# A change to a kernel

A Trainium2 kernel in raw Bass. Each change is traced through the code before it is run; then its result is given, and at the end why.

## The inputs

The reference program's inputs, by name, type and shape:

~~~text
x: float32 [4, 256, 128]
ctx_1024: float32 [4, 1601, 128]
L0_xattn_Wq: float32 [128, 128]
L0_xattn_bq: float32 [128]
L0_xattn_Wk: float32 [128, 128]
L0_xattn_bk: float32 [128]
L0_xattn_Wv: float32 [128, 128]
L0_xattn_bv: float32 [128]
L0_xattn_Wo: float32 [128, 128]
L0_xattn_bo: float32 [128]
L0_ffn_Wr: float32 [8, 128]
L0_ffn_W1: float32 [8, 128, 512]
L0_ffn_b1: float32 [8, 512]
L0_ffn_Wo: float32 [512, 128]
L0_ffn_bo: float32 [128]
L0_ffn_gamma: float32 [128]
L0_ffn_beta: float32 [128]
~~~

## The kernel

This version passes the check below. Parts that the changes do not touch are left out, as marked.

~~~python
from contextlib import ExitStack
import numpy as np
import concourse.bass as bass
from concourse import mybir
F32 = mybir.dt.float32
BF16 = mybir.dt.bfloat16
I32 = mybir.dt.int32
ALU = mybir.AluOpType
ACT = mybir.ActivationFunctionType
AX = mybir.AxisListType
P = 128
B, L, D = 4, 256, 128
NK = 1601
H, DH = 16, 8
TOPK = NK // 2
NI, NE = 512, 8
KC = 13
KR = NK - (KC - 1) * P
QT = L // P
G = 2 * QT
NG = B * H * QT // G
NT = B * H * QT
RING = 4
CUT = 1024
PART = DH * 3
# ... lines 26 to 32 left out
SLOPE = 1.0 / (2 * NK * 0.4)
STIFF = 600.0
BISECT = 48
# ... lines 36 to 42 stand in the diff
    with ExitStack() as es:
        def sb(name, shape, dt=F32):
            return es.enter_context(nc.sbuf_tensor(name, shape, dt))
        def sem(name):
            return es.enter_context(nc.semaphore(name))
        k_parts = nc.dram_tensor("k_parts", [B * H * PART, NK], BF16).ap()
        q_parts = [nc.dram_tensor(f"q_parts{g}", [B * H * PART, L], BF16).ap() for g in range(3)]
        heads_T = nc.dram_tensor("heads_T", [B * H * DH, L], F32).ap()
# ... lines 51 to 54 left out
        kst_flat = sb("kst", [P, 4 * NK], BF16)
        kst = kst_flat[:].rearrange("p (a k) -> p a k", a=4)
        qst = sb("qst", [P, 4, L], BF16)
        PT = [sb(f"PT{i}", [P, KC, L]) for i in range(2)]
        V_all = sb("V_all", [P, KC, B * D])
# ... lines 60 to 70 left out
        bad = sb("bad", [P, G])
        bad2 = sb("bad2", [P, G])
        badf = sb("badf", [1, 1])
        badi = sb("badi", [1, G + 1], I32)
# ... lines 75 to 84 left out
        Z = sb("Z", [P, NT])
# ... lines 86 to 99 left out
        ident = sb("ident", [P, P])
        heads1 = sb("heads1", [P, H])
        ranks = sb("ranks", [P, NV - 1])
        firsts = sb("firsts", [P, NE])
        ones = sb("ones", [P, 1])
        wo = sb("wo", [P, D])
        wr = sb("wr", [P, NE])
        bqc, bkc = sb("bqc", [P, 1]), sb("bkc", [P, 1])
        bob, bfb, gab, beb = (sb(n, [P, D]) for n in ("bob", "bfb", "gab", "beb"))
        eps5, eps12 = sb("eps5", [P, 1]), sb("eps12", [P, 1])
        ps = es.enter_context(nc.psum_tensor("ps", [P, 8, 512], F32))
        psf = ps[:].rearrange("p a b -> p (a b)")
        used = [0]
        def carve(n, dt=F32):
            a = S[:, used[0]:used[0] + n]
            used[0] += n
            if dt == BF16:
                a = a.bitcast(BF16)
            return a
# ... lines 119 to 133 left out
        nkrow = carve(D)
        cov = carve(D)
        mb = carve(H)
        kb = carve(1)
        zq = carve(L)
        var = carve(QT * H).rearrange("p (t h) -> p t h", t=QT)
        sig = carve(QT * H).rearrange("p (t h) -> p t h", t=QT)
        stats = carve(QT * 6).rearrange("p (t s) -> p t s", t=QT)
# ... lines 142 to 184 stand in the diff
        s_ppe = sem("s_ppe")
        s_pdve = sem("s_pdve")
# ... lines 187 to 196 left out
        s_badc = sem("s_badc")
        s_sel = sem("s_sel")
        s_exp = sem("s_exp")
        s_p = sem("s_p")
# ... lines 201 to 203 left out
        s_cb = sem("s_cb")
        s_vst = sem("s_vst")
# ... lines 206 to 212 stand in the diff
        s_epb = sem("s_epb")
        s_exb = sem("s_exb")
        s_hq = sem("s_hq")
        s_hn = sem("s_hn")
        s_hb = sem("s_hb")
        s_hc = sem("s_hc")
# ... lines 219 to 224 left out
        s_xc = sem("s_xc")
# ... lines 226 to 228 left out
        s_oc = sem("s_oc")
        s_mk = sem("s_mk")
        s_xm = sem("s_xm")
        s_xu = sem("s_xu")
        s_gl = sem("s_gl")
        s_dn = sem("s_dn")
        s_ads = sem("s_ads")
        s_st2 = sem("s_st2")
        s_sd2 = sem("s_sd2")
        s_fin = sem("s_fin")
# ... lines 239 to 245 stand in the diff
            return bass.ds(t, n)
        def steps(eng, run):
            def stages(s):
                return [0 <= s - i < NG for i in range(5)] + [s + 1 < NG]
            for s in range(4):
                run(s, stages(s))
            with eng.Fori(4, NG - 1) as s:
# ... lines 253 to 257 left out
        def _(sp):
# ... lines 259 to 261 left out
            for dst, src in consts:
                sp.dma_start(dst[:, :], src).then_inc(s_const, 16)
            for dst, src in ((bvb, bv), (bob, bo), (bfb, bf), (gab, gamma), (beb, beta)):
                sp.dma_start(dst[:, :], src.rearrange("(a d) -> a d", a=1).broadcast_to([P, D])).then_inc(s_const, 16)
            sp.wait_ge(s_cset, 1)
            full = (KC - 1) * P
            with sp.Fori(0, B) as b:
                sp.wait_ge(s_pdve, b * NDV)
                sp.dma_start(cT, ctxT[bass.ds(b * D, D), :]).then_inc(s_pin, 16)
                sp.dma_start(cx[:, 0:KC - 1, 0:D],
                             ctx[bass.ds(b * NK, full), :].rearrange("(c p) d -> p c d", p=P)).then_inc(s_pin, 16)
                sp.dma_start(cx[0:KR, KC - 1, 0:D], ctx[bass.ds(b * NK + full, KR), :]).then_inc(s_pin, 16)
                sp.dma_start(xin, x[bass.ds(b * L, L), :].rearrange("(t p) d -> p t d", p=P)).then_inc(s_pin, 16)
                sp.wait_ge(s_pdve, b * NDV + 5)
                for g in range(3):
                    dst = q_parts[g][bass.ds(b * H * PART, H * PART), :].rearrange("(r j) q -> r j q", j=3)
                    for j in range(3):
                        sp.dma_start(dst[:, j, :], qp[g]).then_inc(s_pout, 16)
                sp.wait_ge(s_pdve, b * NDV + 10)
                dst = k_parts[bass.ds(b * H * PART, H * PART), :].rearrange("(r j) k -> r j k", j=3)
                for j in range(3):
                    sp.dma_start(dst[:, j, :], kp[j]).then_inc(s_pout, 16)
            sp.wait_ge(s_pout, B * 12 * 16)
            def stacked(s):
                if not isinstance(s, int) or s >= 2:
                    sp.wait_ge(s_sc, 2 * G * (s - 1))
                if not isinstance(s, int) or s >= 1:
                    sp.wait_ge(s_stk, 96 * s)
                slot = s % 2 * 2
                for g in range(3):
                    sp.dma_start(kst[32 * g:32 * g + PART, bass.ds(slot, 2), :],
                                 k_parts[bass.ds(s * 2 * PART, 2 * PART), :]
                                 .rearrange("(a r) k -> r a k", a=2)).then_inc(s_stk, 16)
                    sp.dma_start(qst[32 * g:32 * g + PART, bass.ds(slot, 2), :],
                                 q_parts[g][bass.ds(s * 2 * PART, 2 * PART), :]
# ... lines 297 to 324 stand in the diff
                    sp.dma_start(heads_T[bass.ds((s - 4) * 2 * DH + DH, DH), :], osb[1][:]).then_inc(s_aw[1], 16)
                if on[3]:
                    sp.wait_ge(s_ao, 2 * (s - 3) + 1)
                    sp.dma_start(heads_T[bass.ds((s - 3) * 2 * DH, DH), :], osb[0][:]).then_inc(s_aw[0], 16)
# ... lines 329 to 340 stand in the diff
            pool.memset(qst[:], 0.0)
            pool.memset(ones[:], 1.0)
# ... lines 343 to 345 left out
            pool.memset(c_aim[:], float(NK - 2 * (TOPK - AIM)))
# ... lines 347 to 392 left out
            def lay_v(g, a):
# ... lines 394 to 397 left out
                pool.tensor_copy(vst[a][0:KR, KC - 1, :],
                                 V_all[0:KR, KC - 1, bass.ds(g * 2 * DH + a * DH, DH)]).then_inc(s_vst, 1)
            pool.wait_ge(s_pdve, B * NDV)
            def run(s, on):
# ... lines 402 to 408 left out
                        for h in range(2):
                            correct(s - 1, r, h)
# ... lines 411 to 431 stand in the diff
                act.wait_ge(s_pst, b + 1)
                act.activation(rstd, agg[:, :, 1], ACT.Sqrt, bias=eps5[:]).then_inc(s_pact, 1)
                act.wait_ge(s_pdve, b * NDV)
                act.wait_ge(s_ppe, b * NPE + 2)
                act.activation(kf, psf[:, 0:NK], ACT.Identity, bias=bkc[:]).then_inc(s_pact, 1)
                act.wait_ge(s_ppe, b * NPE + 4)
                act.activation(xnT, ps[:, 4, 0:L], ACT.Copy).then_inc(s_pact, 1)
                act.wait_ge(s_pdve, b * NDV + 8)
                act.activation(sig, var, ACT.Sqrt).then_inc(s_pact, 1)
            act.wait_ge(s_pdve, B * NDV)
            def count(g, r, k):
# ... lines 443 to 447 left out
                elif k % 2 == 0:
                    act.wait_ge(s_thr[r], 2 * g + k // 2 + 1)
                    act.activation(a_wait[:, k // 2:k // 2 + 1], ones[:], ACT.Copy)
# ... lines 451 to 460 left out
            def copy_b(g, k):
                act.wait_ge(s_tb, g * G + k + 1)
                q = slice(k % 2 * P, k % 2 * P + P)
                act.activation(PT[k // 2][:, 8:12, q], ps[:, 4, :].rearrange("p (c q) -> p c q", c=4), ACT.Copy)
                act.activation(PT[k // 2][0:KR, 12, q], ps[0:KR, 5, 0:P], ACT.Copy).then_inc(s_cb, 1)
            def head_out(g, a):
                act.wait_ge(s_av, 2 * g + a + 1)
                if not isinstance(g, int) or g >= 1:
                    act.wait_ge(s_aw[a], 16 * g)
# ... lines 470 to 502 stand in the diff
                        count(s - 1, k, 0)
                        count(s - 1, k, 1)
# ... lines 505 to 525 left out
                        count(s - 1, k, 3)
# ... lines 527 to 542 stand in the diff
            pe.wait_ge(s_cset, 1)
            with pe.Fori(0, B) as b:
# ... lines 545 to 547 left out
                vps = psf[:, 4 * 512:4 * 512 + KC * P].rearrange("p (c d) -> p c d", c=KC)
                for c in range(KC):
                    m = P if c < KC - 1 else KR
                    mm = pe.matmul(vps[0:m, c, :], cT[:, c * P:c * P + m], wv, start=True, stop=True)
                mm.then_inc(s_ppe, 1)
                for c in range(4):
                    n = min(512, NK - 512 * c)
                    mm = pe.matmul(ps[:, c, 0:n], wk, cT[:, 512 * c:512 * c + n], start=True, stop=True)
                mm.then_inc(s_ppe, 1)
                pe.wait_ge(s_pdve, b * NDV + 2)
                for c in range(KC):
                    m = P if c < KC - 1 else KR
                    mm = pe.matmul(ps[:, 6, 0:D + 1], cx[0:m, c, 0:D], cx[0:m, c, :],
                                   start=(c == 0), stop=(c == KC - 1))
                mm.then_inc(s_ppe, 1)
                for t in range(QT):
                    mm = pe.transpose(ps[:, 4, t * P:t * P + P], xn[:, t, :], ident[:])
                mm.then_inc(s_ppe, 1)
# ... lines 566 to 571 left out
                pe.matmul(ps[:, 5, 0:L], wq, xnT, start=True, stop=True).then_inc(s_ppe, 1)
# ... lines 573 to 577 left out
                pe.matmul(ps[:, 4, 0:L], cov, qf, start=True, stop=True).then_inc(s_ppe, 1)
                pe.wait_ge(s_pdve, b * NDV + 7)
                for t in range(QT):
                    pe.matmul(ps[:, 7, t * 32:t * 32 + H], zq[:, t * P:t * P + P], heads1[:], start=True, stop=True)
                    mm = pe.matmul(ps[:, 7, t * 32 + H:t * 32 + 2 * H], qf[:, t * P:t * P + P], mb,
                                   start=True, stop=True)
                mm.then_inc(s_ppe, 1)
            pe.wait_ge(s_pdve, B * NDV)
            def transposes_a(g, k):
                t = g * G + k
                pe.wait_ge(s_p, t + 1)
                if not isinstance(g, int) or g * G + k >= 1:
                    pe.wait_ge(s_cb, t)
                for c in range(8):
                    mm = pe.transpose(ps[:, 4 + c // 4, c % 4 * P:c % 4 * P + P],
                                      E[k % 2][:, c * P:c * P + P], ident[:])
                mm.then_inc(s_ta, 1)
            def transposes_b(g, k):
                t = g * G + k
                pe.wait_ge(s_ca, t + 1)
                for c in range(8, KC):
                    m = P if c < KC - 1 else KR
                    mm = pe.transpose(ps[0:m, 4 + (c - 8) // 4, c % 4 * P:c % 4 * P + P],
                                      E[k % 2][:, c * P:c * P + m], ident[:])
                mm.then_inc(s_tb, 1)
            def head(g, a):
                pe.wait_ge(s_cb, g * G + 2 * a + 2)
                pe.wait_ge(s_ca, g * G + 2 * a + 2)
                pe.wait_ge(s_vst, 2 * g + a + 1)
                if not isinstance(g, int) or 2 * g + a >= 1:
                    pe.wait_ge(s_ao, 2 * g + a)
                for c in range(KC):
                    m = P if c < KC - 1 else KR
                    mm = pe.matmul(ps[0:DH, 6, 0:L], vst[a][0:m, c, :], PT[a][0:m, c, :],
                                   start=(c == 0), stop=(c == KC - 1))
                mm.then_inc(s_av, 1)
            def scores(s, k):
# ... lines 615 to 617 left out
                for piece in range(2):
                    if not isinstance(s, int) or s * G + k >= 1:
                        pe.wait_ge(s_ev, 2 * G * s + 2 * k - 1 + piece)
                    a, e = (0, CUT) if piece == 0 else (CUT, NK)
                    while a < e:
                        n = min(512, e - a)
                        mm = pe.matmul(psf[:, a:a + n], qst[:, bass.ds(slot, 1), k % 2 * P:k % 2 * P + P]
                                       .rearrange("p a q -> p (a q)"),
                                       kst[:, bass.ds(slot, 1), a:a + n].rearrange("p a k -> p (a k)"),
                                       start=True, stop=True)
# ... lines 628 to 716 stand in the diff
                    if on[0] and k < G - 1:
# ... lines 718 to 726 left out
                    if k == 3 and on[3]:
# ... lines 728 to 753 stand in the diff
            dve.wait_ge(s_cset, 1)
            def parts(src, res, out3):
                dve.tensor_copy(out3[0], src)
                dve.drain()
                dve.tensor_tensor(res, src, out3[0], ALU.subtract)
# ... lines 759 to 764 left out
            with dve.Fori(0, B) as b:
# ... lines 766 to 784 left out
                dve.tensor_tensor(V_all[0:KR, KC - 1, bass.ds(b * D, D)], vps[0:KR, KC - 1, :],
                                  bvb[0:KR, :], ALU.add).then_inc(s_pdve, 1)
                dve.wait_ge(s_ppe, o + 3)
                dve.tensor_scalar(gram, ps[:, 6, 0:D + 1], 1.0 / NK, None, ALU.mult).then_inc(s_pdve, 1)
# ... lines 789 to 803 left out
                dve.tensor_tensor(zq, ps[:, 4, 0:L], qf, ALU.mult).then_inc(s_pdve, 1)
                dve.wait_ge(s_ppe, o + 9)
                st = ps[:, 7, 0:QT * 32].rearrange("p (t s) -> p t s", t=QT)
                dve.tensor_scalar(var, st[:, :, 0:H], 0.0, None, ALU.max).then_inc(s_pdve, 1)
# ... lines 808 to 828 left out
            def settle(g):
                c = col(g * G, G)
                n = NV - 1
                for i in range(3):
                    src = cand if i == 0 else cand2
# ... lines 834 to 867 left out
                dve.tensor_tensor(bad[:], bad[:], nxt[:], ALU.add).then_inc(s_badr, 1)
# ... lines 869 to 902 left out
            def break_tie(g, k, above, under):
# ... lines 904 to 912 left out
                dve.tensor_tensor_scan(y[:], y[:], y[:], 0.0, ALU.add, ALU.add)
# ... lines 914 to 918 left out
                dve.tensor_tensor(sc, sc, y[:], ALU.add)
# ... lines 920 to 967 stand in the diff
                dve.tensor_tensor(eone[h], elog[h], top1, ALU.is_equal).then_inc(s_one, 1)
            def tokens(h, e):
                if h * NE + e >= 2:
# ... lines 971 to 1006 stand in the diff
                        t = s * G + k
                        for piece in range(2):
                            a, n = (0, CUT) if piece == 0 else (CUT, NK - CUT)
                            dve.wait_ge(s_sc, 2 * t + piece + 1)
                            dve.tensor_scalar(S_at(s % RING, k, a, n), psf[:, a:a + n], shift[:, col(t)], None,
                                              ALU.add, ALU.max, accum_out=mx[:, k, piece:piece + 1]
# ... lines 1013 to 1017 left out
                    if on[3]:
# ... lines 1019 to 1021 left out
                        dve.scalar_tensor_tensor(e, S_at(g % RING, k), thr[:, col(g * G + k)], e,
# ... lines 1023 to 1029 stand in the diff
                    dve.drain()
                    dve.tensor_scalar(nmax[:, col(s * G, G)], nmax[:, col(s * G, G)], -1.0, None, ALU.mult)
# ... lines 1032 to 1039 stand in the diff
                    rows = dve.value_load(badi[0:1, G:G + 1], min_val=0, max_val=G * MOST)
                    with dve.If(rows > 0):
                        with dve.Fori(0, G) as k:
                            mine = dve.value_load(badi[0:1, bass.ds(k, 1)], min_val=0, max_val=MOST)
# ... lines 1044 to 1046 left out
                            with dve.Else():
                                with dve.If(mine > 0):
                                    dve.tensor_copy(lo[:], thr[:, col(g * G + k)])
                                    dve.tensor_copy(hi[:], thr[:, col(g * G + k)])
                                    dve.drain()
# ... lines 1052 to 1075 stand in the diff
    nc = bacc.Bacc("TRN2", target_bir_lowering=False, num_devices=1)
    a = {k: np.asarray(v) for k, v in inputs.items()}
    head_of = np.arange(P) // DH
    arrays = {
        "x": a["x"].reshape(B * L, D),
        "ctx": a["ctx_1024"].reshape(B * NK, D),
        "ctxT": a["ctx_1024"].transpose(0, 2, 1).reshape(B * D, NK),
        "WqT": a["L0_xattn_Wq"].T, "bq": a["L0_xattn_bq"],
# ... lines 1084 to 1093 left out
        "firsts": np.tile(np.arange(NE, 0, -1, dtype=np.float32), (P, 1)),
# ... lines 1095 to 1104 left out
~~~

## The check

Each version is built for the chip and then run in the instruction-level simulator with its race detector on. The run must end, and the outputs must be finite and agree with the reference within bounds. A version can fail by a data race, a semaphore race, a deadlock, NaN or inf, wrong values, a read of memory that it has not written, or a refusal by the build. The simulator fills memory that was never written with NaN and refuses most reads of bytes that still belong to an earlier tile.

## Change 1, to the kernel above

~~~diff
--- before.py
+++ after.py
@@ -36,7 +36,6 @@
 BIG = 1e30
 LOST = 1024.0
 MOST = P * (int(LOST) + 1)
-HT = B * QT // 2
 QSCALE = float(1.0 / np.sqrt(DH))
 def build(nc, x, ctx, ctxT, WqT, bq, WkT, bk, WvT, bv, WoT, bo, WrT, W1, b1, Wf, bf, gamma, beta,
           ident_in, blocks_in, heads_in, ranks_in, firsts_in, picks_in, out):
@@ -142,43 +141,43 @@
         agg = carve(QT * 2).rearrange("p (t s) -> p t s", t=QT)
         rstd = carve(QT)
         assert used[0] <= RING * G * NK
+        T = QT * P
         def carve_from(slot):
             used[0] = slot * G * NK
-        def halves(n=HT * P):
-            return [carve(n) for _ in range(2)]
-        def tiles(arr, n=HT):
-            return [a.rearrange("p (t d) -> p t d", t=n) for a in arr]
+        def each(n, m=B):
+            return [carve(n) for _ in range(m)]
+        def tiles(arr):
+            return [a.rearrange("p (t d) -> p t d", t=QT) for a in arr]
         carve_from(0)
-        ecT, ecn, ecnT, xb, x1, xn2 = (halves() for _ in range(6))
-        rz = halves(HT * H)
-        est, eag = tiles(halves(HT * 6)), tiles(halves(HT * 2))
-        estd = halves(HT)
+        xb = each(T)
+        ecT, ecn, ecnT, x1, xn2, xnT2 = (each(T, 2) for _ in range(6))
+        xm = each(T, 2)
+        rz, estd, emx = each(QT * H), each(QT), each(QT)
+        est, eag, elog, eone = (tiles(each(QT * n)) for n in (6, 2, NE, NE))
+        b1s = carve(NI)
         assert used[0] <= G * NK
         carve_from(1)
-        w1s = carve(NE * NI).rearrange("p (e n) -> p e n", e=NE)
+        for a in (ecT, ecn, ecnT, x1, xn2, xnT2):
+            a += each(T, 2)
         wfs = carve(NI // P * D).rearrange("p (c d) -> p c d", c=NI // P)
-        b1s = carve(NI)
-        xnT2 = halves()
-        elog, eone = tiles(halves(HT * NE)), tiles(halves(HT * NE))
-        emx = halves(HT)
+        hT = [carve(NI * QT).rearrange("p (c q) -> p c q", c=NI // P) for _ in range(2)]
         assert used[0] <= 2 * G * NK
         carve_from(2)
-        xm = [carve(HT * P) for _ in range(2)]
-        hT = [carve(NI // P * HT * P).rearrange("p (c q) -> p c q", c=NI // P)]
+        hT += [carve(NI * QT).rearrange("p (c q) -> p c q", c=NI // P) for _ in range(2)]
+        xnb, x1b, ey = (each(T) for _ in range(3))
         assert used[0] <= 3 * G * NK
-        carve_from(3)
-        hT += [carve(NI // P * HT * P).rearrange("p (c q) -> p c q", c=NI // P)]
-        xnb, x1b, ey = (halves() for _ in range(3))
-        assert used[0] <= 4 * G * NK
+        assert NE + (NE + 2) // 3 < KC and NI == 4 * P and B == 4
+        def w1_at(e, c):
+            return (V_all[:, e, c * P:c * P + P] if c < 3 else
+                    V_all[:, NE + e // 3, e % 3 * P:e % 3 * P + P])
         kfree = kst_flat[:].bitcast(F32)
         picks = kfree[0:NE, 0:NE * P]
-        oneT = [kfree[0:NE, NE * P + h * HT * P:NE * P + (h + 1) * HT * P] for h in range(2)]
-        kfree_b = kst_flat[:]
-        used_b = 2 * (NE * P + 2 * HT * P)
-        picks_b = kfree_b[0:NE, used_b:used_b + NE * P]
+        oneT = [kfree[0:NE, NE * P + b * T:NE * P + b * T + T] for b in range(B)]
+        used_b = 2 * (NE * P + B * T)
+        picks_b = kst_flat[0:NE, used_b:used_b + NE * P]
         used_b += NE * P
-        oneT_b = [kfree_b[0:NE, used_b + h * HT * P:used_b + (h + 1) * HT * P] for h in range(2)]
-        assert used_b + 2 * HT * P <= 4 * NK
+        oneT_b = [kst_flat[0:NE, used_b + b * T:used_b + b * T + T] for b in range(B)]
+        assert used_b + B * T <= 4 * NK
         s_const = sem("s_const")
         s_cset = sem("s_cset")
         s_pin = sem("s_pin")
@@ -206,7 +205,7 @@
         s_av = sem("s_av")
         s_ao = sem("s_ao")
         s_aw = [sem(f"s_aw{a}") for a in range(2)]
-        s_ein = [sem(f"s_ein{h}") for h in range(2)]
+        s_ein = [sem(f"s_ein{h}") for h in range(B)]
         s_ex = sem("s_ex")
         s_ew = sem("s_ew")
         s_epk = sem("s_epk")
@@ -239,7 +238,15 @@
         s_out = sem("s_out")
         NCONST = 17
         NPE, NDV, NAC = 9, 10, 4
-        UP1 = [4, 5, 6, 0]
+        ps_bad = ps[0:1, 7, 0:G]
+        CHAIN = [2, 3, 2, 5]
+        def ps_chain(b):
+            return ps[:, CHAIN[b], 0:T]
+        def ps_up(b, c):
+            return ps[:, b % 2 * 2 + c // 2, c % 2 * T:c % 2 * T + T]
+        def ps_down(b):
+            return ps[:, b % 2 * 2, 0:T]
+        ps_mask = ps[:, 7, 0:T]
         def S_at(slot, k, a=0, n=NK):
             return S[:, bass.ds((slot * G + k) * NK + a, n)]
         def col(t, n=1):
@@ -297,28 +304,33 @@
                                  .rearrange("(a r) k -> r a k", a=2)).then_inc(s_stk, 16)
             stacked(0)
             def epilogue_loads(s):
+                if s == NG - 1:
+                    for a in range(2):
+                        sp.wait_ge(s_aw[a], 16 * (NG // B) * (B - 1))
+                    sp.wait_ge(s_vst, (B - 1) * H)
+                    sp.dma_start(V_all[:, 0:NE, 0:3 * P], W1[:, :, 0:3 * P].rearrange("e d n -> d e n")).then_inc(s_ew, 16)
+                    for e in range(0, NE, 3):
+                        n = min(3, NE - e)
+                        sp.dma_start(V_all[:, NE + e // 3, 0:n * P].rearrange("p (e n) -> p e n", e=n),
+                                     W1[e:e + n, :, 3 * P:].rearrange("e d n -> d e n")).then_inc(s_ew, 16)
                 if s == NG:
                     sp.wait_ge(s_p, G * (NG - RING + 1))
-                    for h in range(2):
-                        sp.dma_start(xb[h].rearrange("p (n d) -> p n d", n=HT),
-                                     x[h * HT * P:(h + 1) * HT * P, :].rearrange("(n p) d -> p n d", p=P)
-                                     ).then_inc(s_ex, 16)
-                    for a in range(2):
-                        sp.wait_ge(s_aw[a], 16 * (NG // B) * (B - 1))
-                    sp.dma_start(ecT[0].rearrange("p (b q) -> p b q", b=2),
-                                 heads_T[0:2 * D, :].rearrange("(b r) q -> r b q", b=2)).then_inc(s_ein[0], 16)
-                    sp.dma_start(ecT[1][:, 0:L], heads_T[2 * D:3 * D, :]).then_inc(s_ein[1], 16)
+                    for b in range(2):
+                        sp.dma_start(ecT[b], heads_T[b * D:b * D + D, :]).then_inc(s_ein[b], 16)
+                    for b in range(B):
+                        sp.dma_start(xb[b].rearrange("p (n d) -> p n d", n=QT),
+                                     x[b * T:b * T + T, :].rearrange("(n p) d -> p n d", p=P)).then_inc(s_ex, 16)
+                    sp.dma_start(b1s[0:NE, :], b1).then_inc(s_ew, 16)
                     sp.wait_ge(s_sc, 2 * NT)
                     sp.dma_start(picks, picks_in).then_inc(s_epk, 16)
                 if s == NG + 1:
                     sp.wait_ge(s_p, G * (NG - RING + 2))
-                    sp.dma_start(w1s, W1.rearrange("e d n -> d e n")).then_inc(s_ew, 16)
+                    sp.dma_start(ecT[2], heads_T[2 * D:3 * D, :]).then_inc(s_ein[2], 16)
                     sp.dma_start(wfs, Wf.rearrange("(c p) d -> p c d", p=P)).then_inc(s_ew, 16)
-                    sp.dma_start(b1s[0:NE, :], b1).then_inc(s_ew, 16)
             def run(s, on):
                 if on[5]:
                     stacked(s + 1)
-                if not on[0]:
+                else:
                     epilogue_loads(s)
                 if on[4]:
                     sp.wait_ge(s_ao, 2 * (s - 4) + 2)
@@ -329,12 +341,12 @@
             steps(sp, run)
             for a in range(2):
                 sp.wait_ge(s_aw[a], 16 * NG)
-            sp.dma_start(ecT[1][:, L:2 * L], heads_T[3 * D:4 * D, :]).then_inc(s_ein[1], 16)
-            for h in range(2):
-                sp.wait_ge(s_fin, h + 1)
-                sp.dma_start(out[h * HT * P:(h + 1) * HT * P, :].rearrange("(n p) d -> p n d", p=P),
-                             ey[h].rearrange("p (n d) -> p n d", n=HT)).then_inc(s_out, 16)
-            sp.wait_ge(s_out, 32)
+            sp.dma_start(ecT[3], heads_T[3 * D:4 * D, :]).then_inc(s_ein[3], 16)
+            for b in range(B):
+                sp.wait_ge(s_fin, b + 1)
+                sp.dma_start(out[b * T:b * T + T, :].rearrange("(n p) d -> p n d", p=P),
+                             ey[b].rearrange("p (n d) -> p n d", n=QT)).then_inc(s_out, 16)
+            sp.wait_ge(s_out, 16 * B)
         @block.gpsimd
         def _(pool):
             pool.memset(kst_flat[:], 0.0)
@@ -411,21 +423,21 @@
                 if on[3]:
                     lay_v(s - 3, 1)
                 if not on[0] and s == NG:
-                    pool.wait_ge(s_ex, 32)
-                    for h in range(2):
-                        pool.tensor_tensor(xb[h].rearrange("p (n d) -> p n d", n=HT),
-                                           xb[h].rearrange("p (n d) -> p n d", n=HT),
-                                           bob[:].unsqueeze(1).broadcast_to([P, HT, D]), ALU.add).then_inc(s_exb, 1)
+                    pool.wait_ge(s_ex, 16 * B)
+                    for h in range(B):
+                        pool.tensor_tensor(xb[h].rearrange("p (n d) -> p n d", n=QT),
+                                           xb[h].rearrange("p (n d) -> p n d", n=QT),
+                                           bob[:].unsqueeze(1).broadcast_to([P, QT, D]), ALU.add).then_inc(s_exb, 1)
                     pool.wait_ge(s_epk, 16)
                     pool.tensor_copy(picks_b, picks).then_inc(s_epb, 1)
             steps(pool, run)
-            pool.wait_ge(s_p, NT)
-            for h in range(2):
+            pool.wait_ge(s_p, G * (NG - RING + 3))
+            for h in range(B):
                 pool.wait_ge(s_xn, h + 1)
                 for dst, src, vec in ((xnb, xn2, bfb), (x1b, x1, beb)):
-                    pool.tensor_tensor(dst[h].rearrange("p (n d) -> p n d", n=HT),
-                                       src[h].rearrange("p (n d) -> p n d", n=HT),
-                                       vec[:].unsqueeze(1).broadcast_to([P, HT, D]), ALU.add).then_inc(s_ads, 1)
+                    pool.tensor_tensor(dst[h].rearrange("p (n d) -> p n d", n=QT),
+                                       src[h].rearrange("p (n d) -> p n d", n=QT),
+                                       vec[:].unsqueeze(1).broadcast_to([P, QT, D]), ALU.add).then_inc(s_ads, 1)
         @block.scalar
         def _(act):
             with act.Fori(0, B) as b:
@@ -470,33 +482,48 @@
                 act.activation(osb[a][:], ps[0:DH, 6, 0:L], ACT.Copy).then_inc(s_ao, 1)
             def heads_back(h):
                 act.wait_ge(s_hb, h + 1)
-                act.activation(ecnT[h], ps[:, 5 if h else 1, :], ACT.Copy).then_inc(s_hc, 1)
+                act.activation(ecnT[h], ps_chain(h), ACT.Copy).then_inc(s_hc, 1)
             def deviation(h):
                 act.wait_ge(s_st1, h + 1)
                 act.activation(estd[h], eag[h][:, :, 1], ACT.Sqrt, bias=eps5[:]).then_inc(s_sd1, 1)
             def normed_T(h):
                 act.wait_ge(s_xt, h + 1)
-                act.activation(xnT2[h], ps[:, 4 if h else 3, :], ACT.Copy).then_inc(s_xc, 1)
+                act.activation(xnT2[h], ps_chain(h), ACT.Copy).then_inc(s_xc, 1)
             def choice_T(h):
                 act.wait_ge(s_ot, h + 1)
-                act.activation(oneT_b[h], ps[0:NE, 6 if h else 1, :], ACT.Copy)
-                act.activation(oneT[h], ps[0:NE, 6 if h else 1, :], ACT.Copy).then_inc(s_oc, 1)
+                act.activation(oneT_b[h], ps_chain(h)[0:NE, :], ACT.Copy)
+                act.activation(oneT[h], ps_chain(h)[0:NE, :], ACT.Copy).then_inc(s_oc, 1)
             def gelu(h):
                 act.wait_ge(s_xu, NE * (h + 1))
                 for c in range(NI // P):
-                    act.activation(hT[h][:, c, :], ps[:, UP1[c] if h else c, :], ACT.Gelu).then_inc(s_gl, 1)
+                    act.activation(hT[h][:, c, :], ps_up(h, c), ACT.Gelu).then_inc(s_gl, 1)
             def last_deviation(h):
                 act.wait_ge(s_st2, h + 1)
                 act.activation(estd[h], eag[h][:, :, 1], ACT.Sqrt, bias=eps12[:]).then_inc(s_sd2, 1)
-            def first_half(s, k):
+            def early_parts(s, k):
+                if (s, k) == (NG, 1):
+                    heads_back(0)
+                    heads_back(1)
                 if (s, k) == (NG, 2):
-                    heads_back(0)
+                    deviation(0)
+                    deviation(1)
+                if (s, k) == (NG, 3):
+                    normed_T(0)
+                    normed_T(1)
                 if (s, k) == (NG + 1, 0):
-                    deviation(0)
-                if (s, k) == (NG + 1, 1):
-                    normed_T(0)
+                    choice_T(0)
+                    choice_T(1)
+                if (s, k) == (NG + 1, 2):
+                    heads_back(2)
                 if (s, k) == (NG + 1, 3):
-                    choice_T(0)
+                    deviation(2)
+                if (s, k) == (NG + 2, 0):
+                    normed_T(2)
+                    choice_T(2)
+                if (s, k) == (NG + 2, 3):
+                    gelu(0)
+                if (s, k) == (NG + 3, 2):
+                    gelu(1)
             def run(s, on):
                 for k in range(G):
                     if on[1]:
@@ -527,16 +554,18 @@
                     if k == 3 and on[3]:
                         head_out(s - 3, 0)
                     if not on[0]:
-                        first_half(s, k)
+                        early_parts(s, k)
             steps(act, run)
-            heads_back(1)
-            deviation(1)
-            normed_T(1)
-            gelu(0)
-            choice_T(1)
+            heads_back(3)
+            deviation(3)
             last_deviation(0)
-            gelu(1)
             last_deviation(1)
+            normed_T(3)
+            choice_T(3)
+            gelu(2)
+            last_deviation(2)
+            gelu(3)
+            last_deviation(3)
         @block.tensor
         def _(pe):
             pe.wait_ge(s_const, 16 * NCONST)
@@ -628,89 +657,120 @@
                         a += n
                     mm.then_inc(s_sc, 1)
             def heads_by_query(h):
-                pe.wait_ge(s_ein[h], 16 * (h + 1))
-                if h:
+                pe.wait_ge(s_ein[h], 16)
+                if h == 2:
+                    pe.wait_ge(s_oc, 1)
+                if h == 3:
                     pe.wait_ge(s_cb, NT)
-                for t in range(HT):
-                    mm = pe.transpose(ps[:, 4 if h else 0, t * P:t * P + P], ecT[h][:, t * P:t * P + P], ident[:])
+                for t in range(QT):
+                    mm = pe.transpose(ps_chain(h)[:, t * P:t * P + P], ecT[h][:, t * P:t * P + P], ident[:])
                 mm.then_inc(s_hq, 1)
             def heads_back(h):
                 pe.wait_ge(s_hn, h + 1)
-                for t in range(HT):
-                    mm = pe.transpose(ps[:, 5 if h else 1, t * P:t * P + P], ecn[h][:, t * P:t * P + P], ident[:])
+                for t in range(QT):
+                    mm = pe.transpose(ps_chain(h)[:, t * P:t * P + P], ecn[h][:, t * P:t * P + P], ident[:])
                 mm.then_inc(s_hb, 1)
             def project(h):
                 pe.wait_ge(s_hc, h + 1)
-                if h:
-                    pe.wait_ge(s_ao, 2 * NG)
-                for t in range(HT):
-                    mm = pe.matmul(ps[:, 6 if h else 2, t * P:t * P + P], ecnT[h][:, t * P:t * P + P], wo[:],
+                for t in range(QT):
+                    mm = pe.matmul(ps_chain(h)[:, t * P:t * P + P], ecnT[h][:, t * P:t * P + P], wo[:],
                                    start=True, stop=True)
                 mm.then_inc(s_wo, 1)
             def normed_T(h):
                 pe.wait_ge(s_xn, h + 1)
-                for t in range(HT):
-                    mm = pe.transpose(ps[:, 4 if h else 3, t * P:t * P + P], xn2[h][:, t * P:t * P + P], ident[:])
+                for t in range(QT):
+                    mm = pe.transpose(ps_chain(h)[:, t * P:t * P + P], xn2[h][:, t * P:t * P + P], ident[:])
                 mm.then_inc(s_xt, 1)
             def route(h):
                 pe.wait_ge(s_xc, h + 1)
-                for t in range(HT):
-                    mm = pe.matmul(ps[:, 5 if h else 0, t * NE:t * NE + NE], xnT2[h][:, t * P:t * P + P], wr[:],
+                for t in range(QT):
+                    mm = pe.matmul(ps_chain(h)[:, t * NE:t * NE + NE], xnT2[h][:, t * P:t * P + P], wr[:],
                                    start=True, stop=True)
                 mm.then_inc(s_rt, 1)
             def choice_T(h):
                 pe.wait_ge(s_one, h + 1)
-                for t in range(HT):
-                    mm = pe.transpose(ps[0:NE, 6 if h else 1, t * P:t * P + P], eone[h][:, t, :], ident[:])
+                for t in range(QT):
+                    mm = pe.transpose(ps_chain(h)[0:NE, t * P:t * P + P], eone[h][:, t, :], ident[:])
                 mm.then_inc(s_ot, 1)
+            LATE_MASK = (0, 6)
             def mask(h, e):
                 if h + e == 0:
                     pe.wait_ge(s_epb, 1)
+                if (h, e) == LATE_MASK:
                     pe.wait_ge(s_sel, NG)
                 if e == 0:
                     pe.wait_ge(s_oc, h + 1)
                 if h + e > 0:
                     pe.wait_ge(s_xm, h * NE + e)
-                pe.matmul(ps[:, 7, :], picks_b[:, e * P:e * P + P], oneT_b[h], start=True, stop=True).then_inc(s_mk, 1)
+                pe.matmul(ps_mask, picks_b[:, e * P:e * P + P], oneT_b[h], start=True, stop=True).then_inc(s_mk, 1)
             def up(h, e):
-                bank = UP1 if h else [0, 1, 2, 3]
                 if e == 0:
                     mask(h, 0)
-                    pe.wait_ge(s_ew, 48)
-                    if h:
-                        pe.wait_ge(s_gl, 1)
+                    pe.wait_ge(s_ew, 96)
+                    if h == 1:
+                        pe.wait_ge(s_oc, 3)
+                    if h >= 2:
+                        pe.wait_ge(s_st2, h - 1)
                     for c in range(NI // P):
-                        pe.matmul(ps[:, bank[c], :], b1s[0:NE, c * P:c * P + P], oneT[h], start=True, stop=False)
+                        pe.matmul(ps_up(h, c), b1s[0:NE, c * P:c * P + P], oneT[h],
+                                  start=(c % 2 == 0), stop=False)
+                if (h, e) == LATE_MASK:
+                    mask(h, e)
                 pe.wait_ge(s_xm, h * NE + e + 1)
-                if e + 1 < NE:
+                if e + 1 < NE and (h, e + 1) != LATE_MASK:
                     mask(h, e + 1)
                 for c in range(NI // P):
-                    mm = pe.matmul(ps[:, bank[c], :], w1s[:, e, c * P:c * P + P], xm[e % 2],
-                                   start=False, stop=(e == NE - 1))
+                    mm = pe.matmul(ps_up(h, c), w1_at(e, c), xm[e % 2][:, 0:T],
+                                   start=False, stop=(e == NE - 1 and c % 2 == 1))
                 mm.then_inc(s_xu, 1)
             def down(h):
-                for t in range(HT):
+                pe.wait_ge(s_gl, NI // P * (h + 1))
+                for t in range(QT):
                     for c in range(NI // P):
-                        if t == 0:
-                            pe.wait_ge(s_gl, h * (NI // P) + (c if h else 3) + 1)
-                        mm = pe.matmul(ps[:, 2 if h else 1, t * P:t * P + P], hT[h][:, c, t * P:t * P + P], wfs[:, c, :],
+                        mm = pe.matmul(ps_down(h)[:, t * P:t * P + P], hT[h][:, c, t * P:t * P + P], wfs[:, c, :],
                                        start=(c == 0), stop=(c == NI // P - 1))
                 mm.then_inc(s_dn, 1)
-            def first_half(s, k):
+            def early_parts(s, k):
                 if (s, k) == (NG, 0):
                     heads_by_query(0)
+                    heads_by_query(1)
+                    heads_back(0)
+                    heads_back(1)
                 if (s, k) == (NG, 1):
-                    heads_back(0)
+                    project(0)
+                    project(1)
+                if (s, k) == (NG, 2):
+                    normed_T(0)
+                    normed_T(1)
                 if (s, k) == (NG, 3):
-                    project(0)
+                    for b in range(2):
+                        route(b)
+                        choice_T(b)
+                if s == NG + 1 and k < 3:
+                    up(0, 2 * k)
+                    up(0, 2 * k + 1)
+                if (s, k) == (NG + 1, 0):
+                    heads_by_query(2)
                 if (s, k) == (NG + 1, 1):
-                    normed_T(0)
+                    heads_back(2)
                 if (s, k) == (NG + 1, 2):
-                    route(0)
+                    project(2)
                 if (s, k) == (NG + 1, 3):
-                    choice_T(0)
-                if s == NG + 2:
-                    up(0, k)
+                    normed_T(2)
+                if (s, k) == (NG + 2, 0):
+                    route(2)
+                    choice_T(2)
+                    up(0, 6)
+                    up(0, 7)
+                if s == NG + 2 and k > 0:
+                    up(1, 2 * k - 2)
+                    up(1, 2 * k - 1)
+                if (s, k) == (NG + 3, 0):
+                    up(1, 6)
+                if (s, k) == (NG + 3, 1):
+                    up(1, 7)
+                if (s, k) == (NG + 3, 2):
+                    down(0)
             scores(0, 0)
             def run(s, on):
                 for k in range(G):
@@ -728,26 +788,34 @@
                         head(s - 3, 0)
                     if k == 3 and on[2]:
                         pe.wait_ge(s_badr, s - 1)
-                        pe.matmul(ps[0:1, 7, 0:G], ones[:], bad[:], start=True, stop=True).then_inc(s_badc, 1)
+                        if not on[1]:
+                            pe.wait_ge(s_xm, 6)
+                        pe.matmul(ps_bad, ones[:], bad[:], start=True, stop=True).then_inc(s_badc, 1)
                     if on[3]:
                         transposes_a(s - 3, k)
                     if not on[0]:
-                        first_half(s, k)
+                        early_parts(s, k)
             steps(pe, run)
-            up(0, 4)
-            up(0, 5)
-            heads_by_query(1)
-            up(0, 6)
-            heads_back(1)
-            up(0, 7)
-            project(1)
-            normed_T(1)
-            down(0)
-            route(1)
-            choice_T(1)
-            for e in range(NE):
-                up(1, e)
+            up(2, 0)
             down(1)
+            up(2, 1)
+            heads_by_query(3)
+            up(2, 2)
+            heads_back(3)
+            up(2, 3)
+            project(3)
+            up(2, 4)
+            up(2, 5)
+            normed_T(3)
+            up(2, 6)
+            route(3)
+            up(2, 7)
+            choice_T(3)
+            up(3, 0)
+            down(2)
+            for e in range(1, NE):
+                up(3, e)
+            down(3)
         @block.vector
         def _(dve):
             dve.wait_ge(s_const, 16 * NCONST)
@@ -920,48 +988,47 @@
                 dve.tensor_copy(thr[:, col(t)], lo[:])
                 dve.drain()
             def by_tile(a):
-                return a.rearrange("p (n d) -> p n d", n=HT)
+                return a.rearrange("p (n d) -> p n d", d=D)
             def divide(h):
-                for i in range(2):
-                    a = (2 * h + i) * H * QT
-                    dve.reciprocal(rz[h][:, i * H * QT:(i + 1) * H * QT].rearrange("p (t a) -> p t a", t=QT),
-                                   Z[:, a:a + H * QT].rearrange("p (a t) -> p t a", t=QT))
+                a = h * H * QT
+                dve.reciprocal(rz[h].rearrange("p (t a) -> p t a", t=QT),
+                               Z[:, a:a + H * QT].rearrange("p (a t) -> p t a", t=QT))
                 dve.drain()
                 dve.wait_ge(s_hq, h + 1)
                 dve.tensor_tensor(ecn[h].rearrange("p (a d) -> p a d", d=DH),
-                                  ps[:, 4 if h else 0, :].rearrange("p (a d) -> p a d", d=DH),
-                                  rz[h].unsqueeze(2).broadcast_to([P, HT * H, DH]), ALU.mult).then_inc(s_hn, 1)
+                                  ps_chain(h).rearrange("p (a d) -> p a d", d=DH),
+                                  rz[h].unsqueeze(2).broadcast_to([P, QT * H, DH]), ALU.mult).then_inc(s_hn, 1)
             def statistics(src, h):
-                for t in range(HT):
+                for t in range(QT):
                     dve.bn_stats(est[h][:, t, :], src[h][:, t * P:t * P + P])
                 dve.drain()
-                for t in range(HT):
+                for t in range(QT):
                     ins = dve.bn_aggr(eag[h][:, t, :], est[h][:, t, :])
                 return ins
             def residual(h):
                 dve.wait_ge(s_exb, h + 1)
                 dve.wait_ge(s_wo, h + 1)
-                dve.tensor_tensor(x1[h], ps[:, 6 if h else 2, :], xb[h], ALU.add)
+                dve.tensor_tensor(x1[h], ps_chain(h), xb[h], ALU.add)
                 dve.drain()
                 statistics(x1, h).then_inc(s_st1, 1)
             def norm(h):
                 dve.wait_ge(s_sd1, h + 1)
                 dve.reciprocal(estd[h], estd[h])
                 dve.drain()
-                for t in range(HT):
+                for t in range(QT):
                     q = slice(t * P, t * P + P)
                     ins = dve.tensor_scalar(xn2[h][:, q], x1[h][:, q], eag[h][:, t, 0:1], estd[h][:, t:t + 1],
                                             ALU.subtract, ALU.mult)
                 ins.then_inc(s_xn, 1)
             def choose(h):
-                logits = ps[:, 5 if h else 0, 0:HT * NE].rearrange("p (t e) -> p t e", t=HT)
-                top1 = emx[h].unsqueeze(2).broadcast_to([P, HT, NE])
+                logits = ps_chain(h)[:, 0:QT * NE].rearrange("p (t e) -> p t e", e=NE)
+                top1 = emx[h].unsqueeze(2).broadcast_to([P, QT, NE])
                 dve.wait_ge(s_rt, h + 1)
                 dve.tensor_reduce(emx[h], logits, AX.X, ALU.max)
                 dve.drain()
                 dve.tensor_tensor(elog[h], logits, top1, ALU.is_equal)
                 dve.drain()
-                dve.tensor_tensor(elog[h], elog[h], firsts[:].unsqueeze(1).broadcast_to([P, HT, NE]), ALU.mult)
+                dve.tensor_tensor(elog[h], elog[h], firsts[:].unsqueeze(1).broadcast_to([P, QT, NE]), ALU.mult)
                 dve.drain()
                 dve.tensor_reduce(emx[h], elog[h], AX.X, ALU.max)
                 dve.drain()
@@ -971,36 +1038,59 @@
                     dve.wait_ge(s_xu, h * NE + e - 1)
                 dve.wait_ge(s_mk, h * NE + e + 1)
                 dve.wait_ge(s_xc, h + 1)
-                dve.tensor_tensor(xm[e % 2], ps[:, 7, :], xnT2[h], ALU.mult).then_inc(s_xm, 1)
+                dve.tensor_tensor(xm[e % 2][:, 0:T], ps_mask, xnT2[h], ALU.mult).then_inc(s_xm, 1)
             def add_up(h):
                 dve.wait_ge(s_ads, 2 * h + 2)
                 dve.wait_ge(s_dn, h + 1)
-                dve.tensor_tensor(ey[h], ps[:, 2 if h else 1, :], xnb[h], ALU.add)
+                dve.tensor_tensor(ey[h], ps_down(h), xnb[h], ALU.add)
                 dve.drain()
                 statistics(ey, h).then_inc(s_st2, 1)
             def finish(h):
                 dve.wait_ge(s_sd2, h + 1)
                 dve.reciprocal(estd[h], estd[h])
                 dve.drain()
-                for t in range(HT):
+                for t in range(QT):
                     q = slice(t * P, t * P + P)
                     dve.tensor_scalar(ey[h][:, q], ey[h][:, q], eag[h][:, t, 0:1], estd[h][:, t:t + 1],
                                       ALU.subtract, ALU.mult)
                 dve.drain()
-                dve.tensor_tensor(by_tile(ey[h]), by_tile(ey[h]), gab[:].unsqueeze(1).broadcast_to([P, HT, D]), ALU.mult)
+                dve.tensor_tensor(by_tile(ey[h]), by_tile(ey[h]), gab[:].unsqueeze(1).broadcast_to([P, QT, D]), ALU.mult)
                 dve.drain()
                 dve.tensor_tensor(ey[h], ey[h], x1b[h], ALU.add).then_inc(s_fin, 1)
-            def first_half(s, k):
+            def early_parts(s, k):
+                if (s, k) == (NG, 0):
+                    divide(0)
+                    divide(1)
                 if (s, k) == (NG, 1):
-                    divide(0)
-                if (s, k) == (NG + 1, 0):
                     residual(0)
+                    residual(1)
+                if (s, k) == (NG, 2):
+                    norm(0)
+                    norm(1)
+                if (s, k) == (NG, 3):
+                    choose(0)
+                    choose(1)
+                if s == NG + 1 and k < 3:
+                    tokens(0, 2 * k)
+                    tokens(0, 2 * k + 1)
                 if (s, k) == (NG + 1, 1):
-                    norm(0)
+                    divide(2)
                 if (s, k) == (NG + 1, 3):
-                    choose(0)
-                if s == NG + 2:
-                    tokens(0, k)
+                    residual(2)
+                    norm(2)
+                if (s, k) == (NG + 2, 0):
+                    choose(2)
+                    tokens(0, 6)
+                    tokens(0, 7)
+                if s == NG + 2 and k > 0:
+                    tokens(1, 2 * k - 2)
+                    tokens(1, 2 * k - 1)
+                if (s, k) == (NG + 3, 0):
+                    tokens(1, 6)
+                if (s, k) == (NG + 3, 1):
+                    tokens(1, 7)
+                if (s, k) == (NG + 3, 2):
+                    add_up(0)
             def run(s, on):
                 for k in range(G):
                     if on[0]:
@@ -1023,7 +1113,7 @@
                                                  ALU.is_ge, ALU.mult,
                                                  accum_out=Z[:, col(g * G + k)]).then_inc(s_p, 1)
                     if not on[0]:
-                        first_half(s, k)
+                        early_parts(s, k)
                 if on[0]:
                     dve.drain()
                     dve.tensor_tensor(nmax[:, col(s * G, G)], mx[:, :, 0], mx[:, :, 1], ALU.max)
@@ -1032,8 +1122,8 @@
                 if on[2]:
                     g = s - 2
                     dve.wait_ge(s_badc, g + 1)
-                    dve.tensor_copy(badi[:, 0:G], ps[0:1, 7, 0:G])
-                    dve.tensor_reduce(badf[:], ps[0:1, 7, 0:G], AX.X, ALU.add)
+                    dve.tensor_copy(badi[:, 0:G], ps_bad)
+                    dve.tensor_reduce(badf[:], ps_bad, AX.X, ALU.add)
                     dve.drain()
                     dve.tensor_copy(badi[:, G:G + 1], badf[:])
                     dve.drain()
@@ -1052,24 +1142,32 @@
                                     break_tie(g, k, ALU.is_gt, ALU.is_le)
                     dve.drain().then_inc(s_sel, 1)
             steps(dve, run)
-            tokens(0, 4)
-            tokens(0, 5)
-            divide(1)
-            tokens(0, 6)
-            tokens(0, 7)
-            residual(1)
-            norm(1)
-            choose(1)
-            tokens(1, 0)
-            tokens(1, 1)
-            tokens(1, 2)
-            add_up(0)
-            for e in range(3, NE):
-                tokens(1, e)
-                if e == 3:
-                    finish(0)
+            tokens(2, 0)
+            tokens(2, 1)
             add_up(1)
+            tokens(2, 2)
+            divide(3)
+            tokens(2, 3)
+            tokens(2, 4)
+            residual(3)
+            tokens(2, 5)
+            norm(3)
+            tokens(2, 6)
+            tokens(2, 7)
+            choose(3)
+            tokens(3, 0)
+            tokens(3, 1)
+            add_up(2)
+            tokens(3, 2)
+            finish(0)
+            tokens(3, 3)
             finish(1)
+            tokens(3, 4)
+            finish(2)
+            for e in range(5, NE):
+                tokens(3, e)
+            add_up(3)
+            finish(3)
 def kernel(**inputs):
     import concourse.bacc as bacc
     from concourse.bass_utils import run_bass_kernel_spmd as run
~~~

### Trace

1. The hunks, in order.
 - Constants: `HT` goes. `T = QT*P = 256`, and the tail moves from 2 halves to 4 batches.
 - Carving: S slots 0-2 are recut, and W1 moves into dead columns of `V_all`. `oneT`/`picks_b` are recut in `kst`.
 - Semaphores: `s_ein` becomes 4 semaphores.
 - PSUM names: `CHAIN` is banks 2,3,2,5; `ps_up`/`ps_down` use banks 0-3; `ps_mask`/`ps_bad` use bank 7.
 - SP: W1 loads at s=31, ecT/xb/b1 at 32, ecT[2]/wf at 33.
 - Pool: four `xb` adds, still in `s == NG`, and a wait of `s_p` 124.
 - ACT, PE and DVE: `first_half` becomes `early_parts`, with stages earlier and in pairs. The tails are reordered.

2. Space, with NG=32, G=4 and one slot = 6404 floats.
 - Slot 0: xb 1024, six pairs 3072, xm 512, rz 128, estd/emx 16, small tiles 192, b1s 512 = 5456.
 - Slot 1: 3072+512+2048 = 5632. Slot 2: 2048+3072 = 5120. All fit.
 - `kst`: used_b starts at 2*(1024+1024) = 4096. Adding 1024 gives 5120, and adding 1024 more gives 6144, against 6404. This fits.

3. Can W1 overwrite live V? `w1_at` uses columns 0..383 of chunks 0..10, the values of batches 0-2, which are groups 0..23. SP waits `s_vst, (B-1)*H` = 48 = 2*24 lays. Later lays read columns 384 and up. The `s_aw` wait is 16*8*3 = 384, and `head_out` keeps one write per slot in flight. Closed by the `s_vst` wait.

4. `s_ew`: W1 gives 1+3 DMAs (64), b1s makes it 80 and wfs makes it 96. PE waits for exactly 96, the total, so no partial completion can meet it early.

5. Slots: group 28 is in slot 0, 29 in slot 1 and 30 in slot 2. SP waits `s_p` 116 before slot 0 and 120 before slot 1. Pool waits 124 before slot 2. These are the final counts of those groups.

6. Does `heads_by_query(0)` at (32,0) write bank 2 while DVE evacuates scores? SP loads `ecT[0]` only after `s_p` 116. That increment follows evacuation (31,3) in the DVE queue, which is strict FIFO. PE then waits `s_ein[0]`, so this is ordered.

7. Bank 7. Mask (0,0) at (33,0) could meet the DVE read of `ps_bad` for group 30. PE first runs `transposes_a(30,0)`, which waits `s_p` 121, issued by DVE after that read. The last bad matmul waits `s_xm` 6, and mask (0,6) waits `s_sel` 32. All ordered.

8. Two accumulators share a bank in `ps_up`. c=0 starts and clears the bank's bits, and c=1 with `start=False` overwrites cleared columns. Later matmuls add. This is the idiom in the Trainium skill's PSUM page: first_mm only on the first matmul, with disjoint columns. Bank reuse: `up(1,0)` waits `s_oc` 3; `up(2,0)` waits `s_st2` 1; `up(3,0)` waits `s_st2` 2. `down(h)` waits all of its gelus.

9. Cross-engine progress at s=32, k=0. PE `heads_by_query(0)`, `(1)` feed DVE `divide(0)`, `divide(1)`, whose `s_hn` lets PE `heads_back` through. At k=1, ACT `heads_back` raises `s_hc` and PE `project` raises `s_wo`. DVE then runs `residual(0)` at (32,1).

10. `residual(0)` first runs `dve.wait_ge(s_exb, h + 1)`. Who raises `s_exb`? Only Pool, in `if not on[0] and s == NG:`. That block comes after the round work of the same run: `for h in range(2): correct(s - 1, r, h)` and then `lay_v(s - 3, 1)`. So DVE at (32,1) now waits for the end of Pool's run(32). Before the change `residual(0)` stood at (NG+1, 0), where Pool's run(32) could finish without it.

11. Can Pool finish run(32) with DVE stopped at (32,1)? Pool corrects group 31 round by round. ACT counts group 31 in its k loop: `count(s - 1, k, 0)`, `count(s - 1, k, 1)`, `count(s - 1, k, 3)`, with k as the round. The later rounds therefore need ACT at (32,2) and perhaps (32,3).

12. ACT's early part at (32,2) is `deviation(0)`: `act.wait_ge(s_st1, h + 1)`. `s_st1` is raised at the end of `residual(0)`. ACT therefore cannot reach (32,3), where the round 3 counts are. If `correct` takes round 3 counts, the ring closes: DVE `s_exb` -> Pool `correct` -> ACT (32,3) -> ACT `s_st1` -> DVE.

13. If `correct` needs only counts up to round 2, is there another way round? Those counts are in ACT's part of (32,2), before `deviation(0)`. ACT also has `copy_b(g, k)` there or nearby, waiting `s_tb`. PE `transposes_b` waits `s_ca`. `head` waits `s_cb` and `s_ca` separately, which suggests that the first copy is on another engine, and DVE is the only other PSUM reader. In the DVE k body nothing stands between the `s_p` increment and `early_parts`. A DVE copy of (29,1) would then lie in (32,2), behind the blocked `residual(0)`. That would hold ACT at `copy_b`, and any count behind it. The bodies of `correct`, `copy_a` and the order inside ACT's k loop are left out, so the exact edge is unseen.

14. The SP side does not help. The `xb` loads issue once `s_p` reaches 116, so `s_ex` 64 arrives. What lacks is Pool reaching its wait for it.

15. Remaining places. PE (32,3) runs the bad matmul, waiting `s_badr` 31. DVE's post-loop code shows no `settle`, so that call lies in the k body before `choose(0)`, giving no cycle. At s=33 `tokens(0,2)` waits `s_xu` 1 from `up(0,0)` at (33,0). `up(0,5)` skips the late mask. `xm` alternates correctly, with `s_xu >= h*NE+e-1`. In the tail, `down(1)` follows `up(2,0)`; `up(2,1)` needs tokens(2,1), which precedes `add_up(1)` on DVE. Of `s_st2`, `up(3,0)` needs only 2. `heads_by_query(3)` waits `s_cb` NT before bank 5. These close.

16. Memory hazards, counts and space all close. The riskiest change is `residual(0)` and `residual(1)` pulled to (32,1), while the Pool add that they wait for stays behind the rounds of group 31. Those rounds need ACT steps that in turn wait for `residual`. The forecast is a deadlock in step 32, with doubt left by the unprinted round order.

Verdict before the run: it deadlocks (chance of passing: 30 in 100).

### Result

The version passed the check.

## Why change 1 passed

A near version deadlocked:

~~~text
DeadlockException: Deadlock detected!
simulate(): machine quiescent with 47 timeline(s) still parked — deadlock:
  core 0 I-1174: parked on SemWait { wait: SyncWait { sync_type: semaphore, id: 113, ant_name: Some("s_cnt1"), wait_mode: sem_ge_imm, wait_value: Some(128), wait_reg: None }, receive_overhead_ns: 35 }
  core 0 I-1804: parked on SemWait { wait: SyncWait { sync_type: semaphore, id: 126, ant_name: Some("s_tb"), wait_mode: sem_ge_imm, wait_value: Some(117), wait_reg: None }, receive_overhead_ns: 8 }
[cut]
~~~

From that version to this one:

~~~diff
--- before.py
+++ after.py
@@ -331,4 +331,6 @@
                 if on[5]:
                     stacked(s + 1)
+                else:
+                    epilogue_loads(s)
                 if on[4]:
                     sp.wait_ge(s_ao, 2 * (s - 4) + 2)
@@ -337,6 +339,4 @@
                     sp.wait_ge(s_ao, 2 * (s - 3) + 1)
                     sp.dma_start(heads_T[bass.ds((s - 3) * 2 * DH, DH), :], osb[0][:]).then_inc(s_aw[0], 16)
-                if not on[5]:
-                    epilogue_loads(s)
             steps(sp, run)
             for a in range(2):
@@ -713,5 +713,6 @@
                         pe.wait_ge(s_st2, h - 1)
                     for c in range(NI // P):
-                        pe.matmul(ps_up(h, c), b1s[0:NE, c * P:c * P + P], oneT[h], start=True, stop=False)
+                        pe.matmul(ps_up(h, c), b1s[0:NE, c * P:c * P + P], oneT[h],
+                                  start=(c % 2 == 0), stop=False)
                 if (h, e) == LATE_MASK:
                     mask(h, e)
@@ -721,5 +722,5 @@
                 for c in range(NI // P):
                     mm = pe.matmul(ps_up(h, c), w1_at(e, c), xm[e % 2][:, 0:T],
-                                   start=False, stop=(e == NE - 1))
+                                   start=False, stop=(e == NE - 1 and c % 2 == 1))
                 mm.then_inc(s_xu, 1)
             def down(h):
~~~

As before the change, PE runs `heads_by_query(0)` at (32,0), where it waits `pe.wait_ge(s_ein[h], 16)`. Its source is SP's load of `ecT[0]`. In run(32), SP later waits `sp.wait_ge(s_ao, 2 * (s - 3) + 1)`, value 59. That needs ACT's `head_out(s - 3, 0)` at k == 3, fed by PE's `head(s - 3, 0)` at k == 3.

`else: epilogue_loads(s)` puts the loads before the `s_ao` waits. They need `s_p` 116, which DVE reaches by the end of step 31, so `s_ein[0]` arrives.

The near version called `epilogue_loads(s)` after those waits. The ring was PE on `s_ein[0]`, SP on `s_ao` (59, or already 58 in the wait before it), ACT on PE. The message's `s_tb` 117 is `copy_b(29, 0)` (29*4+0+1), so ACT stood in step 32; its exact k is in lines left out. By the printed order PE cannot pass `heads_by_query(0)` at (32,0), since its load sits behind `s_ao` 59. The `s_cnt1` 128 wait is likely downstream. The rule comes from the code: each queue runs its waits in program order.

The diff's other part is separate. With `start=True` on both halves of a bank, the second clears the first's bits, so W1 would overwrite its bias (Trainium skill, PSUM page). `start=(c % 2 == 0)` prevents that. That fault alone is not run.

On a chip. No chip run of this version is shown, and a pass in the simulator leaves that open.

The trace in hindsight. Steps 12, 13 and 16 went wrong. Step 12 hangs on "If `correct` takes round 3 counts", and step 13 on a copy that "would then lie in (32,2)". No printed line gives either edge, yet step 16 states as fact that "Those rounds need ACT steps that in turn wait for `residual`". Step 10's edge is real, Pool raising `s_exb` after its corrections, but the pass shows that the ring does not close.

The place that mattered was SP's order. Step 6 named SP as the source of `ecT[0]` but did not look at SP's other waits in run(32), and step 9 began at `heads_by_query` without asking either. Step 14 dismissed SP in a sentence, though it rightly had the loads issue at `s_p` 116. The printed `else: epilogue_loads(s)`, ahead of `sp.wait_ge(s_ao, 2 * (s - 4) + 2)`, answers the real question.

Step 8's reasoning on shared banks holds, as do the sums of steps 2 to 4.

To carry over. When a load or its consumer is placed anew in a pipelined step, find the queue that issues its load and check that no wait ahead of that load needs a later part of the consumer's own step. A ring with an assumed edge is a doubt, not a finding.
